# A change to a kernel

A Trainium2 kernel in raw Bass. Each change is traced through the code before it is run; then its result is given, and at the end why.

## The inputs

From the reference program:

~~~python
kernel_name = 'mk_decoder_preln_d2_seqx_r4_c74ec9'
~~~

The reference program's inputs, by name, type and shape:

~~~text
x: float32 [32, 112, 256]
ctx_768: float32 [32, 375, 192]
L0_attn_W_qk: float32 [256, 1024]
L0_attn_b_qk: float32 [1024]
L0_attn_W_v: float32 [256, 512]
L0_attn_b_v: float32 [512]
L0_attn_W_out: float32 [512, 256]
L0_attn_b_out: float32 [256]
L0_attn_ln_gamma: float32 [256]
L0_attn_ln_beta: float32 [256]
L0_xattn_Wq: float32 [256, 256]
L0_xattn_bq: float32 [256]
L0_xattn_Wk: float32 [256, 192]
L0_xattn_bk: float32 [256]
L0_xattn_Wv: float32 [256, 192]
L0_xattn_bv: float32 [256]
L0_xattn_Wo: float32 [256, 256]
L0_xattn_bo: float32 [256]
L0_ffn_gate_w: float32 [256, 8]
L0_ffn_gate_b: float32 [8]
L0_ffn_w1: float32 [8, 256, 1024]
L0_ffn_b1: float32 [8, 1024]
L0_ffn_w2: float32 [8, 1024, 256]
L0_ffn_b2: float32 [8, 256]
L1_attn_ln_g: float32 [256]
L1_attn_ln_b: float32 [256]
L1_attn_W_in: float32 [256, 1152]
L1_attn_b_in: float32 [1152]
L1_attn_W_out: float32 [512, 256]
L1_attn_b_out: float32 [256]
L1_attn_gamma_q: float32 [128]
L1_attn_beta_q: float32 [128]
L1_attn_gamma_k: float32 [128]
L1_attn_beta_k: float32 [128]
L1_xattn_norm_g: float32 [256]
L1_xattn_norm_b: float32 [256]
L1_xattn_tnorm_g: float32 [192]
L1_xattn_tnorm_b: float32 [192]
L1_xattn_Wq: float32 [256, 256]
L1_xattn_bq: float32 [256]
L1_xattn_Wk: float32 [192, 256]
L1_xattn_bk: float32 [256]
L1_xattn_Wv: float32 [192, 256]
L1_xattn_bv: float32 [256]
L1_ffn_router_w: float32 [8, 256]
L1_ffn_w1: float32 [8, 256, 512]
L1_ffn_w2: float32 [8, 512, 256]
~~~

## The kernel

This version passes the check below. Parts that the changes do not touch are left out, as marked.

~~~python
from contextlib import ExitStack
import numpy as np
import concourse.bass as bass
from concourse import mybir
ALU = mybir.AluOpType
ACT = mybir.ActivationFunctionType
F32 = mybir.dt.float32
AX_X = mybir.AxisListType.X
P = 128
EPS = 1e-5
GROUP = 4
ONE = 1
# ... lines 13 to 20 left out
class Chain:
    def __init__(self, eng, sem, before=0, length=None):
        self.eng, self.sem, self.before, self.length, self.n = eng, sem, before, length, 0
    def __call__(self, ins):
        self.n += 1
        ins.then_inc(self.sem, 1)
        self.eng.wait_ge(self.sem, self.before + self.n)
    def close(self):
        assert self.length == self.n, (self.length, self.n)
def decoder(nc, d, out):
    B, T, D = d["x"].shape
    NG = B // GROUP
    GT = GROUP * T
    KD = D // P
    NKV = d["ctx_768"].shape[1]
    DC = d["ctx_768"].shape[2]
    KB = 125
    NJ = NKV // KB
    C1 = DC - P
    XH, XD = 16, D // 16
# ... lines 41 to 43 left out
    AH, AD = 8, 64
    E = 8
# ... lines 46 to 50 left out
    with ctx:
        def sb(name, shape, dt=F32):
            return ctx.enter_context(nc.sbuf_tensor(name, shape, dt))
# ... lines 54 to 58 left out
        def count(name, start=ONE):
            counts.append((sem(name), start))
            return counts[-1][0]
        def start_counts():
            engines = (nc.gpsimd, nc.vector, nc.scalar, nc.tensor, nc.sync)
            for n, (s, start) in enumerate(counts):
# ... lines 65 to 72 left out
        bank = [psum[:, i, :] for i in range(8)]
# ... lines 74 to 79 left out
        cstat = sb("context_stat6", [KB, B * NJ, 6])
# ... lines 81 to 88 left out
        w.ln_gb = sb("w_ln_gb", [P, 2 * KD])
        w.ln_b_wide = sb("w_ln_b_wide", [P, KD, T])
        xa = []
        for n in range(2):
            a = Parts()
# ... lines 94 to 99 stand in the diff
            xa.append(a)
        xa[0].wo = sb("x0_wo", [P, KD, D])
        xa[0].bv = sb("x0_bv", [P, KD])
        xa[1].gb = sb("x1_gb", [P, 8])
        xa[1].b_wide = sb("x1_b_wide", [P, 4, P])
        for a in xa:
            a.wkh = sb(f"x{xa.index(a)}_wk_by_head", [P, 2, 2, P])
            a.wqh = sb(f"x{xa.index(a)}_wq_by_head", [P, KD, 2, P])
        cmv = sb("context_mean_var", [KB, B * NJ, 2])
        crstd = sb("context_rstd", [KB, B * NJ])
# ... lines 110 to 132 left out
        def rows(ap, parts):
# ... lines 134 to 140 left out
        setup_loads = [
            (w.o[:], d["L0_attn_W_out"].rearrange("(k p) n -> p k n", p=P)),
            (w.bv[:], cols(d["L0_attn_b_v"], 4)),
            (w.bo[:], rows(d["L0_attn_b_out"], T)),
            (w.ln_g[:], rows(d["L0_attn_ln_gamma"], T)),
            (w.ln_b[:], rows(d["L0_attn_ln_beta"], T)),
            (xa[0].wo[:], d["L0_xWo_T"].rearrange("(k p) n -> p k n", p=P)),
            (xa[0].bv[:], d["L0_xattn_bv"].rearrange("(k p) -> p k", p=P)),
            (xa[0].post[:], rows(d["L0_xattn_bo"], T)),
        ]
        later_loads = [
# ... lines 152 to 157 stand in the diff
            (w.out[:], d["L1_attn_W_out"].rearrange("(k p) n -> p k n", p=P)),
            (w.b_in_u[:], cols(d["L1_b_in_cols"], 9)),
            (w.b_in_v[:], rows(d["L1_attn_b_in"][512:1024], T)),
            (w.b_out[:], rows(d["L1_attn_b_out"], T)),
            (w.gq[:, 0:1], cols(d["L1_attn_gamma_q"], 1)),
            (w.gq[:, 1:2], cols(d["L1_attn_beta_q"], 1)),
            (w.gq[:, 2:3], cols(d["L1_attn_gamma_k"], 1)),
            (w.gq[:, 3:4], cols(d["L1_attn_beta_k"], 1)),
            (w.ln_gb[:, 0:KD], cols(d["L1_attn_ln_g"], KD)),
            (w.ln_gb[:, KD:2 * KD], cols(d["L1_attn_ln_b"], KD)),
# ... lines 168 to 173 stand in the diff
            (xa[1].gb[:, 0:KD], cols(d["L1_xattn_norm_g"], KD)),
# ... lines 175 to 180 stand in the diff
        head_biases = [(a, d[f"L{n}_xattn_b{q}"]) for n in range(2) for q, a in (("q", xa[n].bq), ("k", xa[n].bk))]
        turned_bias = nc.dram_tensor("biases_by_head", [len(head_biases), KD * P], F32, kind="Internal").ap()
        bias_turned = nc.alloc_semaphore(name="bias_turned")
        later_n = 16 * (len(later_loads) + len(head_biases))
        LATER = 3
# ... lines 186 to 196 left out
        def turn_biases(sp):
            for i, (_, src) in enumerate(head_biases):
# ... lines 199 to 202 left out
        def load_turned(sp):
            sp.wait_ge(bias_turned, 32 * len(head_biases))
            for i, (dst, _) in enumerate(head_biases):
# ... lines 206 to 209 left out
        with nc.Block() as block:
# ... lines 211 to 216 left out
            @block.gpsimd
            def _(pool):
                made = Chain(pool, const_ready)
                made(pool.memset(ident[:], 0.0))
                made(pool.affine_select(out=ident[:], in_=ident[:], compare_op=ALU.not_equal, fill=1.0,
# ... lines 222 to 228 stand in the diff
            for k in range(4):
                pe.matmul(banks[0][0:T, 0:D], wide(w.bv[:, k:k + 1], 1, T), w.o[:, k, :],
                          start=(k == 0), stop=(k == 3))
            for k in range(KD):
                last = pe.matmul(banks[1][0:T, 0:D], wide(xa[0].bv[:, k:k + 1], 1, T), xa[0].wo[:, k, :],
# ... lines 234 to 239 left out
        def fold_wide(pool, wide_ready):
# ... lines 241 to 244 left out
            for k in range(2):
                n = P if k == 0 else C1
                pool.tensor_scalar(xa[1].b_wide[0:n, 2 + k, :], ident[0:n, :], 0.0,
                                   xa[1].gb[0:n, 6 + k:7 + k], ALU.mult, ALU.add).then_inc(wide_ready, 1)
        def fold_pe(pe, wide_ready, folded_ps):
# ... lines 250 to 258 left out
            for m in range(KD):
                for k in range(KD):
                    pe.matmul(bank[0][:, 16 + m:17 + m], xa[1].wqh[:, k, m, :],
                              xa[1].gb[:, KD + k:KD + k + 1], start=(k == 0), stop=(k == KD - 1))
                for k in range(2):
                    n = P if k == 0 else C1
                    pe.matmul(bank[0][:, 32 + m:33 + m], xa[1].wkh[0:n, k, m, :],
                              xa[1].gb[0:n, 6 + k:7 + k], start=(k == 0), stop=(k == 1))
            for k in range(2):
                n = P if k == 0 else C1
# ... lines 269 to 275 stand in the diff
            fold(dve.tensor_tensor(w.b_in_u[:], w.b_in_u[:], bank[0][:, 0:9], ALU.add))
            fold(dve.scalar_tensor_tensor(out=xa[1].bq[:], in0=xa[1].bq[:], scalar=XD ** -0.5,
                                          in1=bank[0][:, 16:16 + KD], op0=ALU.mult, op1=ALU.add))
            fold(dve.tensor_tensor(xa[1].bk[:], xa[1].bk[:], bank[0][:, 32:32 + KD], ALU.add))
            fold(dve.tensor_tensor(xa[1].post[:], xa[1].post[:], bank[0][0:T, D:2 * D], ALU.add))
            for k in range(KD):
# ... lines 282 to 291 stand in the diff
            n, k, h, query = i // 8, i // 4 % 2, i // 2 % 2, i % 2
            if i == 0:
                act.wait_ge(later, later_n)
                act.activation(xa[0].bq[:], xa[0].bq[:], ACT.Copy, scale=XD ** -0.5)
            src, dst = (xa[n].wq, xa[n].wqh) if query else (xa[n].wk, xa[n].wkh)
            parts = src[:, k, :].rearrange("c (p h d) -> c h d p", h=2, d=XD)
            act.activation(dst[:, k, h, :].rearrange("c (d p) -> c d p", d=XD), parts[:, h], ACT.Copy,
                           scale=XD ** -0.5 if query else 1.0)
        def mean_var(dve, chain, six, stats, tmp, width):
            chain(dve.tensor_tensor(tmp[:, 0, :], six[:, :, 1], six[:, :, 4], ALU.add))
            chain(dve.tensor_tensor(tmp[:, 1, :], six[:, :, 1], six[:, :, 4], ALU.subtract))
# ... lines 303 to 331 left out
        env.nc, env.d, env.B, env.T, env.D, env.NG, env.GT, env.KD = (
            nc, d, B, T, D, NG, GT, KD)
        env.NKV, env.DC, env.KB, env.NJ, env.C1, env.XH, env.XD, env.AH = (
            NKV, DC, KB, NJ, C1, XH, XD, AH)
        env.AD, env.E, env.bank, env.x, env.mv, env.rstd, env.ident, env.norm_tmp = (
            AD, E, bank, x, mv, rstd, ident, norm_tmp)
        env.stat6, env.scratch, env.w, env.xa, env.sem, env.count, env.start_counts = (
            stat6, scratch, w, xa, sem, count, start_counts)
# ... lines 340 to 342 left out
        env.k_halves = nc.dram_tensor("k_halves", [B, 2, 2, P, NKV + 1], F32, kind="Internal").ap()
        env.v_rows = nc.dram_tensor("v_rows", [B, P, NJ * XH * (XD + 1)], F32, kind="Internal").ap()
# ... lines 345 to 349 left out
        env.cmv, env.crstd, env.VH = cmv, crstd, XD + 1
        env.fold_wide, env.fold_pe, env.fold_dve, env.FOLDS = fold_wide, fold_pe, fold_dve, FOLDS
# ... lines 352 to 367 left out
def self_attention(e):
    nc, sem, bank, x, mv, rstd, ident, w = e.nc, e.sem, e.bank, e.x, e.mv, e.rstd, e.ident, e.w
    T, D, B, NG, GT, KD, H, HD = e.T, e.D, e.B, e.NG, e.GT, e.KD, e.AH, e.AD
    UNITS = GROUP * 2
    HU = H // 2
    SCORE = (0, 6)
    TURNED, PV = bank[2], bank[3]
    psum, PAIR = e.psum, 2
    JOB = (bank[4], bank[5])
    Y = (0, 0, 1, 1)
# ... lines 378 to 386 left out
    R16 = e.KB // 16 * 16
    with ExitStack() as st:
        def sb(name, shape):
            return st.enter_context(nc.sbuf_tensor(name, shape, F32))
# ... lines 391 to 395 left out
        v = sb("sa_v", [T, 2, GROUP, H, HD])
# ... lines 397 to 401 left out
        crows = sb("sa_ctx_rows", [e.KB, CROWS, e.NJ, e.DC])
        count, flag = e.count, sem
# ... lines 404 to 410 left out
        q_ps, k_ps = count("sa_q_ps"), count("sa_k_ps")
# ... lines 412 to 424 left out
        def least(n):
            return max(n, 0) if type(n) is int else n
# ... lines 427 to 432 left out
        with nc.Block() as block:
            @block.sync
            def _(sp):
# ... lines 436 to 439 left out
                for b in range(B):
# ... lines 441 to 446 left out
                    sp.wait_ge(c_read, ONE + least(b - CROWS + 1))
                    rows_of = e.d["ctx_768"][b].rearrange("(j p) c -> p j c", p=e.KB)
                    for at in (slice(0, R16), slice(R16, e.KB)):
                        sp.dma_start(crows[at, b % CROWS], rows_of[at]).then_inc(c_loaded[b % CROWS], 16)
            @block.tensor
            def _(pe):
                def job(g, j, n):
                    r = g % 2
                    to = JOB[n % 2]
                    if j == "xT":
                        pe.wait_ge(xn_ready, ONE + g * GROUP + GROUP)
                        pe.wait_ge(v_act if n == 0 else v_dve, ONE + g * 2)
                        for s in range(GROUP):
                            last = pe.transpose(to[:, s * T:(s + 1) * T], xn[:, s, n * P:(n + 1) * P],
                                                ident[0:T, 0:T])
                        last.then_inc(xT_ps, 1)
                    if j in ("q", "k"):
                        wt, done, ready, to = (w.q, q_ps, q_ready, JOB[0]) if j == "q" else \
                                              (w.k, k_ps, k_ready, JOB[1])
                        if n == 0:
                            pe.wait_ge(xT_ready, ONE + g * KD + KD)
                        else:
                            pe.wait_ge(ready, ONE + g * 4 + n)
                        if j == "q" and n % 2 == 1:
                            pe.wait_ge(y_done, ONE + least((g - 1) * GROUP + n // 2 + 1))
                        for k in range(KD):
                            last = pe.matmul(to[:, 0:GT], wt[:, k, n * P:(n + 1) * P], xnT[:, r, k, :],
                                             start=(k == 0), stop=(k == KD - 1))
                        last.then_inc(done, 1)
                    if j == "v":
# ... lines 477 to 482 left out
                        if n % 2 == 1:
                            pe.wait_ge(y_done, ONE + least((g - 1) * GROUP + (3 if n == 1 else 4)))
                        for k in range(KD):
                            last = pe.matmul(to[0:T, :], xnT[:, r, k, n * T:(n + 1) * T], w.v[:, k, :],
                                             start=(k == 0), stop=(k == KD - 1))
                        last.then_inc(v_ps, 1)
                def scores(g, u):
# ... lines 490 to 494 left out
                    pe.wait_ge(shifted, ONE + least(g * UNITS + u - 1))
                    for i in range(PAIR):
                        for odd in range(2):
                            at = i * T
                            p0 = HD * odd
                            last = pe.matmul(bank[SCORE[part] + odd][0:T, at:at + T],
                                             qT[p0:p0 + HD, r, PAIR * part + i, s * T:(s + 1) * T],
                                             kT[p0:p0 + HD, r, PAIR * part + i, s * T:(s + 1) * T],
                                             start=True, stop=True)
                    last.then_inc(s_ps, 1)
                def turn_prob(g, u):
                    pe.wait_ge(weighed, ONE + g * UNITS + u + 1)
                    pe.wait_ge(pT_ready, ONE + g * UNITS + u)
                    for i in range(HU):
                        last = pe.transpose(TURNED[0:T, i * T:(i + 1) * T], prob[:, u % 2, i, :], ident[0:T, 0:T])
                    last.then_inc(pT_ps, 1)
                def values(g, u):
# ... lines 512 to 517 left out
                    for i in range(PAIR):
                        for odd in range(2):
                            last = pe.matmul(PV[odd * HD:(odd + 1) * HD, i * T:(i + 1) * T],
# ... lines 521 to 523 left out
                def project(g, s):
                    to = JOB[Y[s]]
                    if s == 3:
                        pe.wait_ge(v_dve, ONE + least(min(g + 1, NG - 1) * 2 + 1))
# ... lines 528 to 531 left out
                    for k in range(4):
                        last = pe.matmul(to[0:T, 0:D], oT[:, s % 2, k, :], w.o[:, k, :],
# ... lines 534 to 542 left out
                e.attention_biases_pe(pe, (TURNED, PV), fold_ps)
                pe.wait_ge(folded, 2)
                for n in range(NG * UNITS):
# ... lines 546 to 552 left out
                    values(g, u)
# ... lines 554 to 559 left out
            def _(act):
                e.make_rstd_act(act, std_ready, std_asked, e.norm_tmp[:, :, 0:X0])
                act.wait_ge(e.qk_loaded, e.qk_n)
                def job(g, j, n):
                    r = g % 2
                    if j == "xT":
                        act.wait_ge(xT_ps, ONE + g * KD + n + 1)
                        act.wait_ge(v_ps, ONE + least((g - 1) * GROUP))
                        act.activation(xnT[:, r, n, :], JOB[n][:, 0:GT], ACT.Copy).then_inc(xT_ready, 1)
                    if j == "q":
                        act.wait_ge(q_ps, ONE + g * 4 + n + 1)
                        act.wait_ge(s_ps, ONE + least(g * UNITS - UNITS))
                        act.activation(qT[:, r, n, :], JOB[0][:, 0:GT], ACT.Identity,
                                       bias=w.bq[:, n:n + 1]).then_inc(q_ready, 1)
                    if j == "k" and g == 0:
                        act.wait_ge(k_ps, ONE + n + 1)
                        act.activation(kT[:, 0, n, :], JOB[1][:, 0:GT], ACT.Identity,
                                       bias=w.bk[:, n:n + 1]).then_inc(k_ready, 1)
                    if j == "v" and n % 2 == 0:
                        act.wait_ge(v_ps, ONE + g * GROUP + n + 1)
                        act.wait_ge(pv_ps, ONE + least(g * UNITS - UNITS))
                        act.activation(v[:, r, n, :, 0:HD], JOB[0][0:T, :].rearrange("t (h e) -> t h e", e=HD),
                                       ACT.Copy).then_inc(v_act, 1)
                def exp(g, u):
                    act.wait_ge(shifted, ONE + g * UNITS + u + 1)
                    act.activation(prob[:, u % 2], prob[:, u % 2], ACT.Exp, scale=HD ** -0.5).then_inc(exp_done, 1)
                def copy_probT(g, u):
                    act.wait_ge(pT_ps, ONE + g * UNITS + u + 1)
                    act.wait_ge(pv_ps, ONE + least(g * UNITS + u - 1))
                    act.activation(probT[:, u % 2].rearrange("t a b -> t (a b)"), TURNED[0:T, 0:HU * T],
                                   ACT.Copy).then_inc(pT_ready, 1)
                def copy_oT(g, u):
                    s, part = divmod(u, 2)
                    act.wait_ge(pv_ps, ONE + g * UNITS + u + 1)
                    act.wait_ge(y_ps, ONE + least(g * GROUP + s - 1))
                    act.activation(oT[:, s % 2, PAIR * part:PAIR * (part + 1), :].rearrange("p a b -> p (a b)"),
                                   PV[:, 0:PAIR * T], ACT.Copy).then_inc(oT_ready, 1)
# ... lines 597 to 615 left out
            def _(dve):
# ... lines 617 to 621 left out
                def row_factors(chain, ready, asked, first, end):
                    e.make_rstd_dve(dve, chain, ready, asked, mv[:, first:end], rstd[:, first:end],
                                    e.norm_tmp[:, :, first:end], False, e.stat6[:, first:end])
# ... lines 625 to 627 left out
                def norm(g, s):
                    dve.wait_ge(xT_ps, ONE + g * KD)
                    b = g * GROUP + s
                    dve.tensor_scalar(xn[:, s, :], x[:, b, :], mv[:, b, 0:1], rstd[:, b:b + 1],
                                      ALU.subtract, ALU.mult).then_inc(xn_ready, 1)
                def job(g, j, n):
                    r = g % 2
                    if j == "k" and g > 0:
                        dve.wait_ge(k_ps, ONE + g * 4 + n + 1)
                        dve.wait_ge(s_ps, ONE + least(g * UNITS - UNITS))
                        dve.tensor_scalar(kT[:, r, n, :], JOB[1][:, 0:GT], w.bk[:, n:n + 1], None,
                                          ALU.add).then_inc(k_ready, 1)
                    if j == "v" and n % 2 == 1:
                        dve.wait_ge(v_ps, ONE + g * GROUP + n + 1)
                        dve.wait_ge(pv_ps, ONE + least(g * UNITS - UNITS))
                        dve.tensor_copy(v[:, r, n, :, 0:HD], JOB[1][0:T, :].rearrange("t (h e) -> t h e", e=HD))\
                           .then_inc(v_dve, 1)
                def shift(g, u):
# ... lines 646 to 651 left out
                    dve.wait_ge(pT_ps, ONE + least(g * UNITS + u - 1))
                    dve.tensor_tensor(prob[:, u % 2].rearrange("t (o i) k -> t o i k", o=2), sc,
                                      wide(m4.unsqueeze(3), 3, T), ALU.subtract).then_inc(shifted, 1)
# ... lines 655 to 669 left out
                def context_stats(g, s):
                    dve.wait_ge(c_loaded[s % CROWS], (g * (GROUP // CROWS) + s // CROWS) * 32 + 32)
                    dve.memset(e.scratch[:, s:s + 1], 0.0)
                    for j in range(e.NJ):
                        last = dve.bn_stats(e.cstat[:, (g * GROUP + s) * e.NJ + j, :], crows[:, s % CROWS, j, :])
# ... lines 675 to 687 left out
                e.attention_biases_dve(dve, (TURNED, PV), fold_ps, folded)
# ... lines 689 to 702 left out
                        job(*j)
                keep_y(NG - 1, GROUP - 1)
def context_writer(e, layer, first, n, tag, sb):
    nc, sem, bank, ident, d = e.nc, e.sem, e.bank, e.ident, e.d
    H, HD, KB, NJ, NKV, DC, C1, VH = e.XH, e.XD, e.KB, e.NJ, e.NKV, e.DC, e.C1, e.VH
# ... lines 708 to 714 stand in the diff
    CW = 2 * P
    F32R = mybir.dt.float32r
    ctxT = sb(tag + "ctxT", [P, TURNED, 2, NKV])
    halves = sb(tag + "halves", [P, 2, 2, 2, NKV + 1], F32R)
    v = sb(tag + "v", [P, 2, NJ, H, VH])
    if layer == 1:
        cnat = sb(tag + "cnat", [KB, LOADS, NJ, CW])
    preset = sem(tag + "preset")
# ... lines 723 to 742 stand in the diff
            for at in (slice(0, R16), slice(R16, KB)):
                sp.dma_start(cnat[at, r, :, 0:DC], rows_of[at]).then_inc(ctx_loaded[r], 16)
    def store(sp, i):
        b = first + i
# ... lines 747 to 757 stand in the diff
        for i in range(n):
            if layer == 1:
                while done < min(n, i + 2 + LOADS):
                    load(sp, done)
                    done += 1
            store(sp, i)
            if layer == 0 and i + LOADS < n:
# ... lines 765 to 771 stand in the diff
            sp.wait_ge(v_stored[r], 16 * ((n + 1 - r) // 2))
    def turn(pe, i):
        pe.wait_ge(cn_ready, ONE + i + 1)
        for k in range(2):
            pe.wait_ge(cT_ready, ONE + least(2 * i + k - 1))
            for j in range(NJ):
                last = pe.transpose(TURN[k][:, j * KB:(j + 1) * KB], cnat[:, i % LOADS, j, k * P:(k + 1) * P],
                                    ident[0:KB, 0:KB])
# ... lines 780 to 803 stand in the diff
                turn(pe, 0)
            if i + 1 < n:
                turn(pe, i + 1)
# ... lines 807 to 818 stand in the diff
            if i == 0:
                copy_cT(act, 0)
            if i + 1 < n:
                copy_cT(act, i + 1)
        if i == 0:
            act.wait_ge(preset, PRESETS)
        for m in range(2):
            act.wait_ge(k_ps, ONE + 2 * i + m + 1)
            if i >= 2:
# ... lines 828 to 845 stand in the diff
                              0.0, None, ALU.mult).then_inc(preset, 1)
# ... lines 847 to 852 stand in the diff
                                     e.crstd[:, row:row + 1], ALU.subtract, ALU.mult)
        last.then_inc(cn_ready, 1)
    def vector(dve, i):
        if layer == 1:
            if i == 0:
                norm(dve, 0)
                norm(dve, 1)
            if i + 2 < n:
                norm(dve, i + 2)
        for m in range(2):
# ... lines 863 to 873 stand in the diff
def project_context(e):
    nc, sem, bank = e.nc, e.sem, e.bank
    B = e.B
    with ExitStack() as st:
        def sb(name, shape, dt=F32):
            return st.enter_context(nc.sbuf_tensor(name, shape, dt))
        c = context_writer(e, 0, 0, B, "p0_", sb)
        ctmp = sb("p0_ctmp", [e.KB, 3, B * e.NJ])
# ... lines 882 to 891 left out
        with nc.Block() as block:
# ... lines 893 to 924 left out
            def _(dve):
# ... lines 926 to 946 left out
                for i in range(B):
# ... lines 948 to 953 left out
                    if i == ASK:
                        chain = Chain(dve, c_chain)
                        e.make_rstd_dve(dve, chain, c_std, c_asked, e.cmv, e.crstd[:], ctmp, False, e.cstat, e.DC)
                        dve.wait_ge(folded_ps, 1)
                        e.fold_dve(dve, fold_chain)
def cross_attention(e, layer):
    nc, sem, psum, bank, x, mv, rstd, ident, d = e.nc, e.sem, e.psum, e.bank, e.x, e.mv, e.rstd, e.ident, e.d
    T, D, B, NG, KD, H, HD = e.T, e.D, e.B, e.NG, e.KD, e.XH, e.XD
    KB, NJ, NKV = e.KB, e.NJ, e.NKV
    HU, SU, HALF = e.XU, e.SU, e.HALF
    a = e.xa[layer]
    n_ = f"x{layer}_"
    ST = (bank[4], bank[5])
    PV, JOB = bank[6], bank[7]
    NU = GROUP * SU
    SS = SU * NJ
    VW, VH = P // HU, e.VH
    VROW = NJ * H * VH
# ... lines 972 to 978 left out
    with ExitStack() as st:
        def sb(name, shape, dt=F32):
            return st.enter_context(nc.sbuf_tensor(n_ + name, shape, dt))
        def count(name):
            return e.count(n_ + name)
# ... lines 984 to 990 left out
        kP = sb("kP", [P, 2, PAIRS, NKV + 1], F32R)
        v = sb("v", [P, 2, NJ * H * VH + VW - VH])
        mx = sb("neg_max", [T, RING, HU])
        diag = sb("diag", [T, RING, HU, T], F32R)
        ones = sb("ones", [T, KB], F32R)
        probT = sb("probT", [KB, 2, NJ, HU, T])
        o4T = sb("o4T", [P, 2, SU, T])
        rinv = sb("rinv", [T, H])
        o = sb("o", [T, H, HD])
# ... lines 1000 to 1002 left out
        zeroed, made = flag("zeroed"), flag("made")
# ... lines 1004 to 1015 left out
        def all_groups(eng, group):
            group(0, True, False)
            with eng.Fori(1, NG - 1) as g:
# ... lines 1019 to 1021 left out
        with nc.Block() as block:
            @block.sync
            def _(sp):
                def load_keys(g, s, half):
                    b = g * GROUP + s
                    r = s % 2
                    sp.wait_ge(st_ps, ONE + since(g, NU * NJ, SS * (s - 2) + (half + 1) * SS // 2))
                    parts = e.k_halves[bass.ds(b, 1)].rearrange("b h l (d p) n -> (b h) (l d) (p n)", d=HD)
                    pairs = slice(half * PAIRS // 2, (half + 1) * PAIRS // 2)
                    for h in range(2):
                        for again in range(2):
                            at = h * HALF + again * 2 * HD
                            sp.dma_start(kP[at:at + 2 * HD, r, pairs, :].rearrange("q p n -> q (p n)").bitcast(F32),
                                         parts[h, :, pairs.start * (NKV + 1):pairs.stop * (NKV + 1)])\
# ... lines 1036 to 1047 left out
                def load_query(g, s):
                    r = s % 2
                    sp.wait_ge(q_stored[r], g * (8 * GROUP) + 16 * (s // 2 + 1))
                    parts = e.q_halves[r].rearrange("h l (d p) t -> h l d (p t)", d=HD)
                    for h in range(2):
                        for l in range(2):
                            for again in range(2):
                                at = h * HALF + (2 * l + again) * HD
                                sp.dma_start(qP[at:at + HD, s, h].rearrange("q p t -> q (p t)").bitcast(F32),
                                             parts[h, l]).then_inc(q_loaded[s], 16)
                def group(g, is_first, last):
                    for s in range(GROUP):
                        if s < GROUP - 2 or not last:
                            to = (g + (s + 2) // GROUP, (s + 2) % GROUP)
                            store_query(*to)
                            load_keys(*to, 0)
                            load_query(*to)
                            load_keys(*to, 1)
                            load_values(*to)
# ... lines 1067 to 1081 left out
            def _(pe):
# ... lines 1083 to 1116 left out
                def exponent(g, i):
# ... lines 1118 to 1122 left out
                    pe.wait_ge(exp_done, ONE + since(g, NU * NJ, i - 1))
                    to = ST[i % 2][0:KB, 0:HU * T]
# ... lines 1125 to 1132 left out
                def values(g, u):
# ... lines 1134 to 1137 left out
                    pe.wait_ge(exp_done, ONE + g * (NU * NJ) + (u + 1) * NJ)
# ... lines 1139 to 1195 left out
                pe.wait_ge(made, 2)
# ... lines 1197 to 1201 left out
            def _(act):
                def clear(r):
                    act.activation(qP[:, r].rearrange("p h a t -> p (h a) t"), wide(ident[:, 0:T].unsqueeze(1), 1, H),
                                   ACT.Copy, scale=0.0).then_inc(zeroed, 1)
# ... lines 1206 to 1208 left out
                def copy_xT(g, s):
# ... lines 1210 to 1212 left out
                    act.activation(xnT[:].rearrange("p k t -> p (k t)"), JOB[:, 0:KD * T],
                                   ACT.Copy).then_inc(xT_ready, 1)
                def exp(g, i):
                    u, c = divmod(i, NJ)
                    act.wait_ge(st_ps, ONE + g * (NU * NJ) + i + 1)
# ... lines 1218 to 1220 left out
                def copy_o4(g, u):
# ... lines 1222 to 1224 left out
                    act.activation(o4T[:, s % 2, q, :], PV[:, 0:T], ACT.Copy).then_inc(o4_ready, 1)
                def copy_oT(g, s):
                    act.wait_ge(oT_ps, ONE + g * GROUP + s + 1)
                    act.wait_ge(y_ps, ONE + since(g, GROUP, s))
                    act.activation(oT[:].rearrange("p k t -> p (k t)"), JOB[:, 0:KD * T],
                                   ACT.Copy).then_inc(oT_ready, 1)
# ... lines 1231 to 1253 left out
            def _(pool):
                def make_diag(g, u):
                    pool.wait_ge(max_done, ONE + g * (2 * NU) + 2 * (u + 1))
                    pool.wait_ge(st_ps, ONE + since(g, NU * NJ, NJ * (u - RING + 1)))
# ... lines 1258 to 1276 left out
            def _(dve):
                dve.memset(v[:, :, VROW:], 0.0).then_inc(made, 1)
                chain = Chain(dve, pre)
                e.make_rstd_dve(dve, chain, std_ready, std_asked, mv, rstd[:], e.norm_tmp, layer == 1, e.stat6)
                dve.tensor_scalar(ones[:], ident[0:T, 0:KB], 0.0, 1.0, ALU.mult, ALU.add).then_inc(made, 1)
                def norm_x(g, s):
                    b = g * GROUP + s
                    dve.wait_ge(xT_ps, ONE + b)
                    dve.tensor_scalar(xn[:], x[:, b, :], mv[:, b, 0:1], rstd[:, bass.ds(b, 1)],
                                      ALU.subtract, ALU.mult).then_inc(xn_ready, 1)
                def split_q(g, s):
# ... lines 1288 to 1297 left out
                    dve.tensor_tensor(q_halves[:, r, :, 1], q_all[:], q_halves[:, r, :, 0], ALU.subtract).then_inc(q_cut, 1)
# ... lines 1299 to 1303 left out
                def normalise(g, s):
# ... lines 1305 to 1307 left out
                    dve.reciprocal(rinv[:], pv[:, :, HD]).then_inc(rinv_done, 1)
# ... lines 1309 to 1353 left out
def experts(e, layer):
    nc, sem, bank, x, mv, rstd, ident, d = e.nc, e.sem, e.bank, e.x, e.mv, e.rstd, e.ident, e.d
    T, D, B, NG, GT, KD, E = e.T, e.D, e.B, e.NG, e.GT, e.KD, e.E
# ... lines 1357 to 1369 left out
    with ExitStack() as st:
        def sb(name, shape, dt=F32):
            return st.enter_context(nc.sbuf_tensor(n_ + name, shape, dt))
        def count(name, start=ONE):
            return e.count(n_ + name, start)
# ... lines 1375 to 1410 left out
        with ExitStack() as inner:
# ... lines 1412 to 1416 left out
            gb = tmp("gate_b", [T, E])
# ... lines 1418 to 1426 left out
            top = tmp("top", [T, 6, B])
# ... lines 1428 to 1436 left out
            row = tmp("row", [T, 2 * B])
# ... lines 1438 to 1445 left out
            with nc.Block() as block:
                @block.sync
                def _(sp):
# ... lines 1449 to 1451 left out
                    if with_bias:
                        sp.dma_start(gb[:], d["L0_ffn_gate_b"].partition_broadcast(T)).then_inc(gate_loads, 16)
# ... lines 1454 to 1463 left out
                def _(pool):
                    made = Chain(pool, const_made)
# ... lines 1466 to 1520 left out
                def _(act):
# ... lines 1522 to 1530 left out
                    act.activation(top[:, 2, :], top[:, 2, :], ACT.Exp).then_inc(exp_done, 1)
                @block.vector
                def _(dve):
# ... lines 1534 to 1536 left out
                    def normed(g):
                        for s in range(GROUP):
                            b = g * GROUP + s
                            dve.tensor_scalar(xn[:, b, :], x[:, b, :], mv[:, b, 0:1], rstd[:, b:b + 1],
                                              ALU.subtract, ALU.mult).then_inc(xn_ready, 1)
# ... lines 1542 to 1603 left out
                    to, step = 0, 1
                    while step < E:
# ... lines 1606 to 1608 left out
                        to, step = 1 - to, 2 * step
# ... lines 1610 to 1688 left out
        with nc.Block() as block:
# ... lines 1690 to 1757 left out
            def _(act):
                def copy_xT(n, i, r):
                    act.wait_ge(turned, TWO + n + 1)
                    width = halves(n) * P
                    act.activation(xT[:, r, :, 0:width],
                                   bank[0][:, 0:KD * SLOTS].rearrange("p (k s) -> p k s", s=SLOTS)[:, :, 0:width],
                                   ACT.Copy).then_inc(xT_copied, 1)
# ... lines 1765 to 1805 left out
        with nc.Block() as block:
# ... lines 1807 to 1828 left out
            def _(pool):
                if layer == 0:
                    late.first_loaded(pool)
                for g in range(NG):
                    if g >= RING:
                        pool.wait_ge(added, 2 * GROUP * (g - RING + 1))
                    for c in range(2):
                        first = ONE + c * (B * T) + g * GT
# ... lines 1837 to 1854 left out
def gated_attention(e):
    nc, sem, bank, x, mv, rstd, ident, w = e.nc, e.sem, e.bank, e.x, e.mv, e.rstd, e.ident, e.w
    T, D, B, NG, GT, KD = e.T, e.D, e.B, e.NG, e.GT, e.KD
    EE = 512
    NE = EE // P
    with ExitStack() as st:
        def sb(name, shape):
            return st.enter_context(nc.sbuf_tensor("ga_" + name, shape, F32))
        def count(name):
            return e.count("ga_" + name)
# ... lines 1865 to 1885 left out
        def least(n):
            return max(n, 0)
        e.start_counts()
        with nc.Block() as block:
            @block.tensor
            def _(pe):
                def turn_in(g):
                    pe.wait_ge(xn_ready, ONE + g * GROUP + GROUP)
                    pe.wait_ge(y_read, ONE + least((g - 1) * GROUP))
# ... lines 1895 to 1899 left out
                def up(g, to, m, done):
# ... lines 1901 to 1903 left out
                    last.then_inc(done, 1)
                def base(g):
                    pe.wait_ge(xT_ready, ONE + g * KD + KD)
                    pe.wait_ge(y_read, ONE + least((g - 1) * GROUP))
                    up(g, bank[2], 2 * NE, z_ps)
                def gate(g, s):
                    pe.wait_ge(u_ready, ONE + least(g * NE + s - 1 if s >= 2 else g * NE))
                    pe.wait_ge(h_ready, ONE + g * NE)
                    up(g, bank[6 + s % 2], s, u_ps)
                def value(g, s):
                    pe.wait_ge(v_biased, ONE + least(g * GROUP + s - 1 if s >= 2 else g * GROUP))
# ... lines 1915 to 1936 left out
                def down(g, s, ms):
                    to = bank[s % 3]
# ... lines 1939 to 1977 left out
            def _(act):
                e.make_rstd_act(act, std1, asked1, e.norm_tmp)
                e.make_rstd_act(act, std2, asked2, e.norm_tmp)
                def copy_xT(g):
                    for k in range(KD):
                        act.wait_ge(xT_ps, ONE + g * KD + k + 1)
                        act.wait_ge(u_ps, ONE + least((g - 1) * NE))
                        act.wait_ge(v_ps, ONE + least((g - 1) * GROUP))
                        act.activation(xnT[:, g % 2, k, :], bank[k][:, 0:GT], ACT.Copy).then_inc(xT_ready, 1)
# ... lines 1987 to 2028 left out
            def _(dve):
# ... lines 2030 to 2032 left out
                def norm(g):
                    dve.wait_ge(xT_ps, ONE + g * KD)
                    for s in range(GROUP):
                        b = g * GROUP + s
                        dve.tensor_scalar(xn[:, s, :], x[:, b, :], mv[:, b, 0:1], rstd[:, b:b + 1],
                                          ALU.subtract, ALU.mult).then_inc(xn_ready, 1)
                def norm1(g, at):
                    if g > 0:
                        dve.wait_ge(tail, g * (2 * GROUP))
                    for s in at:
                        b = g * GROUP + s
                        dve.tensor_scalar(xn1[:, s, :], x[:, b, :], mv[:, b, 0:1], rstd1[:, b:b + 1],
                                          ALU.subtract, ALU.mult).then_inc(xn1_ready, 1)
# ... lines 2046 to 2119 left out
~~~

## The check

Each version is built for the chip and then run in the instruction-level simulator with its race detector on. The run must end, and the outputs must be finite and agree with the reference within bounds. A version can fail by a data race, a semaphore race, a deadlock, NaN or inf, wrong values, a read of memory that it has not written, or a refusal by the build. The simulator fills memory that was never written with NaN and refuses most reads of bytes that still belong to an earlier tile.

## Change 1, to the kernel above

~~~diff
--- before.py
+++ after.py
@@ -94,6 +94,7 @@
             a.wq = sb(f"x{n}_wq", [P, KD, D])
             a.wk = sb(f"x{n}_wk", [P, 2, D])
             a.wv = sb(f"x{n}_wv", [P, 2, D])
+            a.wv_twice = sb(f"x{n}_wv_twice", [P, D])
             a.bq = sb(f"x{n}_bq", [P, KD])
             a.bk = sb(f"x{n}_bk", [P, KD])
             a.post = sb(f"x{n}_post", [T, D])
@@ -152,6 +153,9 @@
             (xa[0].wq[:], d["L0_xWq_T"].rearrange("(k p) n -> p k n", p=P)),
             (xa[0].wk[:, 0, :], d["L0_xWk_T"][0:P, :]),
             (xa[0].wk[0:C1, 1, :], d["L0_xWk_T"][P:DC, :]),
+            (xa[0].wk[C1:P, 1, :], d["L0_xWk_T"][P:DC, :]),
+            (xa[0].wv_twice[0:C1, :], d["L0_xWv_T"][P:DC, :]),
+            (xa[0].wv_twice[C1:P, :], d["L0_xWv_T"][P:DC, :]),
             (xa[0].wv[:, 0, :], d["L0_xWv_T"][0:P, :]),
             (xa[0].wv[0:C1, 1, :], d["L0_xWv_T"][P:DC, :]),
             (w.in_[:], d["L1_attn_W_in"].rearrange("(k p) n -> p k n", p=P)),
@@ -168,6 +172,9 @@
             (xa[1].wq[:], d["L1_xattn_Wq"].rearrange("(k p) n -> p k n", p=P)),
             (xa[1].wk[:, 0, :], d["L1_xattn_Wk"][0:P, :]),
             (xa[1].wk[0:C1, 1, :], d["L1_xattn_Wk"][P:DC, :]),
+            (xa[1].wk[C1:P, 1, :], d["L1_xattn_Wk"][P:DC, :]),
+            (xa[1].wv_twice[0:C1, :], d["L1_xattn_Wv"][P:DC, :]),
+            (xa[1].wv_twice[C1:P, :], d["L1_xattn_Wv"][P:DC, :]),
             (xa[1].wv[:, 0, :], d["L1_xattn_Wv"][0:P, :]),
             (xa[1].wv[0:C1, 1, :], d["L1_xattn_Wv"][P:DC, :]),
             (xa[1].post[:], rows(d["L1_xattn_bv"], T)),
@@ -175,6 +182,7 @@
             (xa[1].gb[:, KD:2 * KD], cols(d["L1_xattn_norm_b"], KD)),
             (xa[1].gb[:, 4:5], cols(d["L1_xattn_tnorm_g"][0:P], 1)),
             (xa[1].gb[0:C1, 5:6], d["L1_xattn_tnorm_g"][P:DC].rearrange("(p a) -> p a", a=1)),
+            (xa[1].gb[C1:P, 5:6], d["L1_xattn_tnorm_g"][P:DC].rearrange("(p a) -> p a", a=1)),
             (xa[1].gb[:, 6:7], cols(d["L1_xattn_tnorm_b"][0:P], 1)),
             (xa[1].gb[0:C1, 7:8], d["L1_xattn_tnorm_b"][P:DC].rearrange("(p a) -> p a", a=1)),
         ]
@@ -222,7 +230,6 @@
                                         base=0, pattern=[[-1, P]], channel_multiplier=1))
                 for n in range(2):
                     wt = xa[n]
-                    made(pool.memset(wt.wk[C1:P, 1, :], 0.0))
                     made(pool.memset(wt.wv[C1:P, 1, :], 0.0))
         def attention_biases_pe(pe, banks, fold_ps):
             pe.wait_ge(loads, 16 * len(setup_loads))
@@ -269,7 +276,7 @@
                 last = pe.matmul(bank[0][0:T, D:2 * D], xa[1].b_wide[0:n, 2 + k, 0:T], xa[1].wv[0:n, k, :],
                                  start=(k == 0), stop=(k == 1))
             last.then_inc(folded_ps, 1)
-        FOLDS = 5 + 4 * KD
+        FOLDS = 6 + 4 * KD
         def fold_dve(dve, fold_chain):
             fold = Chain(dve, fold_chain, 0, FOLDS)
             fold(dve.tensor_tensor(w.b_in_v[:], w.b_in_v[:], bank[1][0:T, :], ALU.add))
@@ -282,10 +289,11 @@
                 fold(dve.tensor_scalar(w.in_[:, k, :], w.in_[:, k, :], w.ln_gb[:, k:k + 1], None, ALU.mult))
                 n = P if k == 0 else C1
                 wqh, wkh, wv = (xa[1].wqh[:, k].rearrange("c h n -> c (h n)"),
-                                xa[1].wkh[0:n, k].rearrange("c h n -> c (h n)"), xa[1].wv[0:n, k, :])
+                                xa[1].wkh[:, k].rearrange("c h n -> c (h n)"), xa[1].wv[0:n, k, :])
                 fold(dve.tensor_scalar(wqh, wqh, xa[1].gb[:, k:k + 1], None, ALU.mult))
-                for wt in (wkh, wv):
-                    fold(dve.tensor_scalar(wt, wt, xa[1].gb[0:n, 4 + k:5 + k], None, ALU.mult))
+                fold(dve.tensor_scalar(wkh, wkh, xa[1].gb[:, 4 + k:5 + k], None, ALU.mult))
+                fold(dve.tensor_scalar(wv, wv, xa[1].gb[0:n, 4 + k:5 + k], None, ALU.mult))
+            fold(dve.tensor_scalar(xa[1].wv_twice[:], xa[1].wv_twice[:], xa[1].gb[:, 5:6], None, ALU.mult))
             fold.close()
         BY_HEAD = 2 * 2 * KD * 2
         def weight_by_head(act, i):
@@ -708,7 +716,8 @@
     D = e.D
     a = e.xa[layer]
     TURN, KEYS = (bank[0], bank[1]), (bank[2], bank[3])
-    V01, V2 = (bank[4], bank[5]), (bank[6], bank[7])
+    V02, V1 = (bank[4], bank[5]), (bank[6], bank[7])
+    SHARES = 3 if layer == 0 else 2
     LOADS = 4 if layer == 0 else 3
     TURNED = 4 if layer == 0 else 2
     R16 = KB // 16 * 16
@@ -723,20 +732,21 @@
     ctx_loaded = [sem(f"{tag}ctx_loaded{r}") for r in range(LOADS)]
     k_stored, v_stored = [sem(tag + "k_even"), sem(tag + "k_odd")], [sem(tag + "v_even"), sem(tag + "v_odd")]
     cn_ready, cT_ps, cT_ready = e.count(tag + "cn_ready"), e.count(tag + "cT_ps"), e.count(tag + "cT_ready")
+    cn_twice = e.count(tag + "cn_twice")
     k_ps, k_high, k_low = e.count(tag + "k_ps"), e.count(tag + "k_high"), e.count(tag + "k_low")
-    v01_ps, v2_ps = e.count(tag + "v01_ps"), e.count(tag + "v2_ps")
-    v01_ready, v2_ready = e.count(tag + "v01_ready"), e.count(tag + "v2_ready")
-    PRESETS = 5
+    v02_ps, v1_ps = e.count(tag + "v02_ps"), e.count(tag + "v1_ps")
+    v02_ready, v1_ready = e.count(tag + "v02_ready"), e.count(tag + "v1_ready")
+    PRESETS = 4
     c = Parts()
     def least(m):
         return max(m, 0)
     def load(sp, i):
         r, b = i % LOADS, first + i
         if layer == 0:
-            sp.wait_ge(v2_ps, ONE + least(i - LOADS + 1))
-            for k in range(2):
-                m = P if k == 0 else C1
-                sp.dma_start(ctxT[0:m, r, k, :], d["ctx_T"][k * P:k * P + m, b, :]).then_inc(ctx_loaded[r], 16)
+            sp.wait_ge(v02_ps, ONE + least(i - LOADS + 1))
+            sp.dma_start(ctxT[:, r, 0, :], d["ctx_T"][0:P, b, :]).then_inc(ctx_loaded[r], 16)
+            for at in (slice(0, C1), slice(C1, P)):
+                sp.dma_start(ctxT[at, r, 1, :], d["ctx_T"][P:DC, b, :]).then_inc(ctx_loaded[r], 16)
         else:
             sp.wait_ge(cT_ps, ONE + least(2 * (i - LOADS + 1)))
             rows_of = d["ctx_768"][b].rearrange("(j p) c -> p j c", p=KB)
@@ -747,11 +757,10 @@
         sp.wait_ge(k_low, ONE + 2 * i + 2)
         sp.dma_start(e.k_halves[b].rearrange("h l p n -> p (h l) n"),
                      halves[:, i % 2].rearrange("p h l n -> p (h l) n").bitcast(F32)).then_inc(k_stored[i % 2], 16)
-        sp.wait_ge(v01_ready, ONE + i + 1)
-        sp.wait_ge(v2_ready, ONE + i + 1)
+        sp.wait_ge(v02_ready, ONE + i + 1)
+        sp.wait_ge(v1_ready, ONE + i + 1)
         sp.dma_start(e.v_rows[b], v[:, i % 2].rearrange("p c h e -> p (c h e)")).then_inc(v_stored[i % 2], 16)
     def sync(sp):
-        sp.wait_ge(preset, 1)
         for i in range(min(n, LOADS)):
             load(sp, i)
         done = LOADS
@@ -765,7 +774,7 @@
                 load(sp, i + LOADS)
     def first_loaded(eng):
         for r in range(LOADS):
-            eng.wait_ge(ctx_loaded[r], 32)
+            eng.wait_ge(ctx_loaded[r], 16 * SHARES)
     def stored(sp):
         for r in range(2):
             sp.wait_ge(k_stored[r], 16 * ((n + 1 - r) // 2))
@@ -780,24 +789,26 @@
             last.then_inc(cT_ps, 1)
     def project(pe, i):
         if layer == 0:
-            pe.wait_ge(ctx_loaded[i % LOADS], 32 * (i // LOADS) + 32)
+            pe.wait_ge(ctx_loaded[i % LOADS], 16 * SHARES * (i // LOADS + 1))
         else:
             pe.wait_ge(cT_ready, ONE + 2 * i + 2)
+        low, top = slice(0, C1), slice(C1, P)
+        cT = ctxT[:, i % TURNED]
+        values = (V02[i % 2][0:KB, 0:D], V1[i % 2][0:KB, 0:D], V02[i % 2][0:KB, D:2 * D])
+        pe.wait_ge(v02_ready, ONE + least(i - 1))
+        pe.wait_ge(v1_ready, ONE + least(i - 1))
+        for j, rows in enumerate((low, top)):
+            pe.matmul(values[j], cT[rows, 1, j * KB:(j + 1) * KB], a.wv_twice[rows, :], start=True, stop=False)
+        pe.wait_ge(k_low, ONE + 2 * i)
+        for m, rows in enumerate((low, top)):
+            pe.matmul(KEYS[m][:, 0:NKV], a.wkh[rows, 1, m, :], cT[rows, 1, :], start=True, stop=False)
         for m in range(2):
-            pe.wait_ge(k_low, ONE + least(2 * i + m - 1))
-            for k in range(2):
-                last = pe.matmul(KEYS[m][:, 0:NKV], a.wkh[:, k, m, :], ctxT[:, i % TURNED, k, :],
-                                 start=(k == 0), stop=(k == 1))
-            last.then_inc(k_ps, 1)
-        for js, to, done, ready in ((range(2), V01[i % 2], v01_ps, v01_ready),
-                                    (range(2, NJ), V2[i % 2], v2_ps, v2_ready)):
-            pe.wait_ge(ready, ONE + least(i - 1))
-            for j in js:
-                at = j % 2 * D
-                for k in range(2):
-                    last = pe.matmul(to[0:KB, at:at + D], ctxT[:, i % TURNED, k, j * KB:(j + 1) * KB],
-                                     a.wv[:, k, :], start=(k == 0), stop=(k == 1))
-            last.then_inc(done, 1)
+            pe.matmul(KEYS[m][:, 0:NKV], a.wkh[:, 0, m, :], cT[:, 0, :], start=False, stop=True).then_inc(k_ps, 1)
+        pe.matmul(values[1], cT[:, 0, KB:2 * KB], a.wv[:, 0, :], start=False, stop=True).then_inc(v1_ps, 1)
+        pe.matmul(values[0], cT[:, 0, 0:KB], a.wv[:, 0, :], start=False, stop=True)
+        for k in range(2):
+            last = pe.matmul(values[2], cT[:, k, 2 * KB:3 * KB], a.wv[:, k, :], start=(k == 0), stop=(k == 1))
+        last.then_inc(v02_ps, 1)
     def tensor(pe, i):
         if layer == 1:
             if i == 0:
@@ -807,12 +818,12 @@
         project(pe, i)
     def all_read(pe):
         pe.wait_ge(k_low, ONE + 2 * n)
-        pe.wait_ge(v01_ready, ONE + n)
-        pe.wait_ge(v2_ready, ONE + n)
+        pe.wait_ge(v02_ready, ONE + n)
+        pe.wait_ge(v1_ready, ONE + n)
     def copy_cT(act, i):
         for k in range(2):
             act.wait_ge(cT_ps, ONE + 2 * i + k + 1)
-            act.wait_ge(v2_ps, ONE + least(i - 1))
+            act.wait_ge(v02_ps, ONE + least(i - 1))
             act.activation(ctxT[:, i % TURNED, k, :], TURN[k][:, 0:NKV], ACT.Copy).then_inc(cT_ready, 1)
     def scalar(act, i):
         if layer == 1:
@@ -828,18 +839,15 @@
                 act.wait_ge(k_stored[i % 2], 16 * (i // 2))
             act.activation(halves[:, i % 2, m, 0, 0:NKV], KEYS[m][:, 0:NKV], ACT.Identity,
                            bias=a.bk[:, m:m + 1]).then_inc(k_high, 1)
-        act.wait_ge(v01_ps, ONE + i + 1)
+        act.wait_ge(v02_ps, ONE + i + 1)
         if i >= 2:
             act.wait_ge(v_stored[i % 2], 16 * (i // 2))
-        act.activation(v[0:KB, i % 2, 0:2, :, 0:HD], V01[i % 2][0:KB, :].rearrange("p (c h e) -> p c h e", c=2, e=HD),
-                       ACT.Copy).then_inc(v01_ready, 1)
+        act.activation(v[0:KB, i % 2, 0:NJ:2, :, 0:HD],
+                       V02[i % 2][0:KB, :].rearrange("p (c h e) -> p c h e", c=2, e=HD),
+                       ACT.Copy).then_inc(v02_ready, 1)
     def presets(dve):
-        if layer == 0:
-            dve.memset(ctxT[C1:P, :, 1, :], 0.0).then_inc(preset, 1)
-        else:
-            dve.memset(cnat[:, :, :, DC:CW], 0.0).then_inc(preset, 1)
         dve.memset(v[:], 0.0).then_inc(preset, 1)
-        dve.wait_ge(preset, 2)
+        dve.wait_ge(preset, 1)
         dve.memset(v[:, :, :, :, HD:VH], 1.0).then_inc(preset, 1)
         for r in range(2):
             dve.tensor_scalar(halves[:, r, :, :, NKV], ident[:, 0:4].rearrange("p (m l) -> p m l", l=2),
@@ -847,6 +855,12 @@
     def norm(dve, i):
         r = i % LOADS
         dve.wait_ge(ctx_loaded[r], 32 * (i // LOADS) + 32)
+        for j in range(NJ):
+            row = (first + i) * NJ + j
+            last = dve.tensor_scalar(cnat[:, r, j, DC:CW], cnat[:, r, j, P:DC], e.cmv[:, row, 0:1],
+                                     e.crstd[:, row:row + 1], ALU.subtract, ALU.mult)
+        last.then_inc(cn_twice, 1)
+        dve.wait_ge(cn_twice, ONE + i + 1)
         for j in range(NJ):
             row = (first + i) * NJ + j
             last = dve.tensor_scalar(cnat[:, r, j, 0:DC], cnat[:, r, j, 0:DC], e.cmv[:, row, 0:1],
@@ -863,11 +877,11 @@
             dve.wait_ge(k_high, ONE + 2 * i + m + 1)
             dve.scalar_tensor_tensor(halves[:, i % 2, m, 1, 0:NKV], KEYS[m][:, 0:NKV], a.bk[:, m:m + 1],
                                      halves[:, i % 2, m, 0, 0:NKV], ALU.add, ALU.subtract).then_inc(k_low, 1)
-        dve.wait_ge(v2_ps, ONE + i + 1)
+        dve.wait_ge(v1_ps, ONE + i + 1)
         if i >= 2:
             dve.wait_ge(v_stored[i % 2], 16 * (i // 2))
-        dve.tensor_copy(v[0:KB, i % 2, 2, :, 0:HD], V2[i % 2][0:KB, 0:D].rearrange("p (h e) -> p h e", e=HD))\
-           .then_inc(v2_ready, 1)
+        dve.tensor_copy(v[0:KB, i % 2, 1, :, 0:HD], V1[i % 2][0:KB, 0:D].rearrange("p (h e) -> p h e", e=HD))\
+           .then_inc(v1_ready, 1)
     c.sync, c.stored, c.tensor, c.all_read = sync, stored, tensor, all_read
     c.scalar, c.presets, c.vector, c.first_loaded = scalar, presets, vector, first_loaded
     return c
~~~

### Trace

**Step 1. Hunks in order.**
- New `wv_twice` [P, D] for each layer.
- Later loads gain `wk[C1:P, 1]`, both halves of `wv_twice`, and `gb[C1:P, 5]` for layer 1.
- The pool memset of `wk[C1:P, 1]` goes, so `const_ready` receives two fewer increments.
- `FOLDS` goes from 5 to 6 plus 4*KD; the `wkh` fold covers all partitions; a `wv_twice` fold is added.
- V banks regroup: chunks 0 and 2 in banks 4/5, chunk 1 in 6/7. `SHARES` is 3 or 2.
- `cn_twice` is added, the V counters are renamed, and `PRESETS` is 4.
- `load` makes three DMAs in layer 0; the `preset` wait in `sync` goes.
- `project` is reordered with 64-row matmuls. `all_read`, `copy_cT`, `scalar`, `presets`, `norm` and `vector` follow.

**Step 2. Shapes.** The load of `wk[C1:P, 1, :]` from `[P:DC]` needs P-C1 = DC-P, hence C1 = 64 and DC = 192. With two D-wide results filling a 512-column bank, D = 256 and KD = 2. NKV is 375 by the `NJ` = 3 chunks of 125 in use. `cnat` has CW = 256, so `DC:CW` is 64 columns and so is `P:DC`. All the new pairs match.

**Step 3. Who writes `wv_twice` and the new `wk` and `gb` rows?** The two DMAs cover partitions 0:64 and 64:128. They are in `later_loads`, and `later_n = 16 * (len(later_loads) + len(head_biases))` grows by itself. `act.wait_ge(later, later_n)` precedes the by-head copy of all `wk` rows. The removed memset no longer writes where the DMA does. The call that makes this wait before layer 0's first `project` is in left-out lines; the old `a.wv` read depended on the same loads. `LATER = 3` has unseen uses; the first three list entries stay the same.

**Step 4. Does something wait for the old count of `const_ready`?** `made` now counts 2 + 2 = 4, formerly 6. Its Chain has no length and waits only on its own n. Any outside literal wait is in left-out lines, and no printed line has one.

**Step 5. Folds.** Five single folds precede the loop. Each k has `w.in_`, `wqh`, `wkh`, `wv`: 8 in all. One more for `wv_twice` gives 14 = 6 + 4*2, so `close` holds. For k = 1, `wkh` rows 64:128 are multiplied by `gb[64:128, 5]`, which the new DMA writes. `wv_twice` takes the same column, so both copies carry gamma. `fold_pe` reads only `wkh[0:n]` and `wv[0:n]`, before `folded_ps`, for which DVE waits.

**Step 6. Layer 0 loads.** Slot r gets 48 per load. `project` waits for 48 at i = 0..3, and 96 at i = 4. Load 4 waits `v02_ps` >= ONE + 1, the last increment of `project(0)`; the Trainium skill's TensorE page says matmuls complete in program order, so every read of slot 0 is finished. Two loads of one slot never overlap. The zero rows of `ctxT` are gone, but the third DMA writes 64:128, so nothing unwritten is read. Layer 1 still waits 32 with `SHARES` = 2.

**Step 7. Presets.** `v` memset gives 1, DVE waits 1, the ones give 2, the two `halves` columns give 4. `act.wait_ge(preset, PRESETS)` with 4 is met. `sync` no longer needs a preset because `ctxT` has no memset. Stores wait `v02_ready`, which comes after ACT's preset wait.

**Step 8. Does `norm` read half-normalised data?** The first pass reads 128:192 and writes 192:256. `last.then_inc(cn_twice, 1)` on an in-order DVE is followed by `dve.wait_ge(cn_twice, ONE + i + 1)`: 2 for i = 0. Only then does the in-place pass overwrite 128:192. Could PE still be reading 192:256 of the slot? For i = 3, `ctx_loaded[0]` >= 64 implies the SP wait `cT_ps` >= ONE + 2, so turn 0 is finished. PE reads both parts after `cn_ready`, issued later on DVE. Transpose k = 1 now gives the 64 channels twice.

**Step 9. Arithmetic of `project`.** values[0] takes rows 0:64 of part 1 with `wv_twice[0:64]`; values[1] takes rows 64:128, the duplicate channels, with the duplicate weights. Each then adds part 0. values[2] uses all 128 rows of part 1 with `a.wv[:, 1]`, whose rows 64:128 are still zeroed by the retained memset, so channels count once. KEYS[0] uses low rows, KEYS[1] top rows, each with its own m. The sums are complete. Both operands of each half matmul start at the same partition, 0 or 64.

**Step 10. Can a start clear an open group?** The whole bank's bits clear per quadrant. In bank 4, values[0] starts, is completed by `start=False, stop=True`, and only then does values[2] start at columns D:2D. It clears bits of a finished sum, not data. Banks 2, 3 and 6 hold one group each. The turns use banks 0 and 1.

**Step 11. Row tiles in one bank.** The PSUM page warns that different row tiles writing one bank at once collide. The sequence is low to bank 4, top to 6, low to 2, top to 3: all different. The next write of bank 2 is a full 128-row matmul that uses both row halves, with the top matmul on bank 3 before it. It shares rows with the low one and therefore is not a disjoint tile running beside it.

**Step 12. PSUM reuse.** For i = 2, V banks wait `v02_ready` and `v1_ready` >= ONE + 1, the copies of i = 0. KEYS wait `k_low` >= ONE + 4, both reads of i = 1; `k_low` comes after `k_high`, so ACT is finished too. `v1_ps` lets DVE read bank 6 while PE is in 4. ACT gets bank 4 only after the last matmul there. Chunk 0 and 2 map to `0:NJ:2`, chunk 1 to index 1.

**Step 13. Deadlock?** `project(i)` needs `vector(i-1)`, whose inputs come from `project(i-1)`. In layer 1, `copy_cT(i+1)` in `scalar(i)` needs `v02_ps` >= ONE + i, that is `project(i-1)`; slot (i+1)%2 was last read there. `turn(i+1)` needs `norm(i+1)`, first in `vector(i-1)`, and `copy_cT(i)`. At i = n-1 no next turn or copy is asked. `all_read` asks 2n of `k_low` and n of `v02_ready` and `v1_ready`, and they reach it. No cycle.

**Step 14. Space.** SBUF grows by 2 KiB per partition; the total cannot be formed from printed lines. `cn_twice` adds a semaphore per writer; the sum is likewise unseen.

**Step 15. Weighing.** No fault stands. What remains open is space and any unseen count on `const_ready`. The riskiest new access is the in-place pass over `cnat[:, r, j, 0:DC]` after the duplicate pass reads it, closed by `dve.wait_ge(cn_twice, ONE + i + 1)`. The forecast is that the version passes.

Verdict before the run: it passes the check (chance of passing: 84 in 100).

### Result

The version passed the check. It also gave the right result on a Trainium2 chip.

## Why change 1 passed

A near version failed with a data race:

~~~text
RaceCondition: Single-core race (core 0)
WRITE(f0_d_cnat) without proper synchronization with prior op READ(f0_d_cnat) which is DVE instruction #1695, but this WRITE is only synchronized with DVE instructions through #1691.
[cut]
~~~

From that version to this one:

~~~diff
--- before.py
+++ after.py
@@ -733,4 +733,5 @@
     k_stored, v_stored = [sem(tag + "k_even"), sem(tag + "k_odd")], [sem(tag + "v_even"), sem(tag + "v_odd")]
     cn_ready, cT_ps, cT_ready = e.count(tag + "cn_ready"), e.count(tag + "cT_ps"), e.count(tag + "cT_ready")
+    cn_twice = e.count(tag + "cn_twice")
     k_ps, k_high, k_low = e.count(tag + "k_ps"), e.count(tag + "k_high"), e.count(tag + "k_low")
     v02_ps, v1_ps = e.count(tag + "v02_ps"), e.count(tag + "v1_ps")
@@ -857,6 +858,10 @@
         for j in range(NJ):
             row = (first + i) * NJ + j
-            dve.tensor_scalar(cnat[:, r, j, DC:CW], cnat[:, r, j, P:DC], e.cmv[:, row, 0:1],
-                              e.crstd[:, row:row + 1], ALU.subtract, ALU.mult)
+            last = dve.tensor_scalar(cnat[:, r, j, DC:CW], cnat[:, r, j, P:DC], e.cmv[:, row, 0:1],
+                                     e.crstd[:, row:row + 1], ALU.subtract, ALU.mult)
+        last.then_inc(cn_twice, 1)
+        dve.wait_ge(cn_twice, ONE + i + 1)
+        for j in range(NJ):
+            row = (first + i) * NJ + j
             last = dve.tensor_scalar(cnat[:, r, j, 0:DC], cnat[:, r, j, 0:DC], e.cmv[:, row, 0:1],
                                      e.crstd[:, row:row + 1], ALU.subtract, ALU.mult)
~~~

The place most easily broken is `norm`. Its first pass reads `cnat[:, r, j, P:DC]` and writes the normalised copy to `DC:CW`. The second pass then normalises `0:DC` in place, over the same `P:DC` columns. What orders them is `last.then_inc(cn_twice, 1)` on the third instruction of the first pass, and `dve.wait_ge(cn_twice, ONE + i + 1)` before the second. Each trip adds one, so the wait needs all increments so far.

The near version lacks exactly these lines. Its message names a WRITE of `f0_d_cnat` after the READ in DVE #1695, synchronised only through #1691. The message does not print the pair's operands, but the added increment and wait order only the `P:DC` reads before the in-place `0:DC` writes, and with them the version passed. The rule comes from the message: a place in DVE order does not count as synchronisation. The Trainium skill's VectorE page states only the read-after-write form of this.

Elsewhere, rows C1:P of `ctxT` and `wk` lose their memsets, but DMAs write them. The half-row matmuls go to different banks, and each sum is closed before `values[2]` starts in its bank.

The trace in hindsight. Step 8 decided it: it named the in-place pass over `P:DC` and closed it with the `cn_twice` wait, which the near version's message confirms. Step 13 is false at its first trip: "turn(i+1) needs norm(i+1), first in vector(i-1)". For i = 0, `norm(1)` stands in `vector(0)`, ahead of any wait there on PE's results, so no cycle follows. Step 7's "Stores wait `v02_ready`" is false for the K store: it waits only for `k_low`, which follows `k_high` and so also comes after ACT's preset wait. The counts of steps 5, 6, 7 and 12 recount correctly: 14 folds, 48 and 96, four presets, ONE + 1 and ONE + 4. Steps 3, 4 and 14 rested partly on left-out lines: the call that makes the first wait on later loads, other uses of `const_ready`, and space. The pass settles these for the check. For step 11, the chip gave the right result; the skill page does not treat a half-row tile followed by a full-row matmul in one bank.

To carry over. When a pass that copies columns is placed before an in-place pass over the same columns on VectorE, look for a semaphore increment on the last reader and a wait before the first overwrite, with a target that grows each trip.
